# A change to a kernel

A Trainium2 kernel in raw Bass. Each change is traced through the code before it is run; then its result is given, and at the end why.

## The inputs

From the reference program:

~~~python
kernel_name = 'mk_prb_d1_jaxref_r4_178328'
_drawn_inputs = setup_inputs
def setup_inputs(seed: int=0):
    np.random.seed(seed)
    _w = jnp.asarray
    def _L0_attn_setup():
        import jax, jax.numpy as jnp
        import numpy as np
        B, T, C = (64, 64, 256)
        N_HEAD, HEAD_SIZE, KV_RANK = (16, 64, 128)
        BLOCK_SIZE = 64
        key = jax.random.key(seed)
        ks = jax.random.split(key, 5)
        HD = N_HEAD * HEAD_SIZE
        def init(k, shape):
            fan_in = shape[0]
            bound = 1.0 / np.sqrt(fan_in)
            return jax.random.uniform(k, shape, jnp.float32, -bound, bound)
        return {'x': jax.random.normal(ks[0], (B, T, C), jnp.float32), 'w_kv_down': init(ks[1], (C, KV_RANK)), 'w_kv_up': init(ks[2], (KV_RANK, 2 * HD)), 'w_q': init(ks[3], (C, HD)), 'w_out': init(ks[4], (HD, C))}
    _L0_attn_in = _L0_attn_setup()
    def _L0_ffn_setup():
        import jax, jax.numpy as jnp
        import numpy as np
        H = 256
        I = 128
        E = 8
        K = 2
        SI = I * 2
        B, S = (2, 256)
        def _mlp(x, gw, uw, dw):
            return jax.nn.silu(x @ gw.T) * (x @ uw.T) @ dw.T
        key = jax.random.key(seed)
        ks = jax.random.split(key, 9)
        s = 0.02
        return {'x': jax.random.normal(ks[0], (B, S, H), jnp.float32), 'gate_w': jax.random.normal(ks[1], (E, H), jnp.float32) * s, 'lb_bias': jnp.zeros((E,), jnp.float32), 'expert_gate_w': jax.random.normal(ks[2], (E, I, H), jnp.float32) * s, 'expert_up_w': jax.random.normal(ks[3], (E, I, H), jnp.float32) * s, 'expert_down_w': jax.random.normal(ks[4], (E, H, I), jnp.float32) * s, 'shared_gate_w': jax.random.normal(ks[5], (SI, H), jnp.float32) * s, 'shared_up_w': jax.random.normal(ks[6], (SI, H), jnp.float32) * s, 'shared_down_w': jax.random.normal(ks[7], (H, SI), jnp.float32) * s}
    _L0_ffn_in = _L0_ffn_setup()
    _d = {'L0_attn_x': _L0_attn_in['x'], 'L0_attn_w_kv_down': _L0_attn_in['w_kv_down'], 'L0_attn_w_kv_up': _L0_attn_in['w_kv_up'], 'L0_attn_w_q': _L0_attn_in['w_q'], 'L0_attn_w_out': _L0_attn_in['w_out'], 'L0_ffn_gate_w': _L0_ffn_in['gate_w'], 'L0_ffn_lb_bias': _L0_ffn_in['lb_bias'], 'L0_ffn_expert_gate_w': _L0_ffn_in['expert_gate_w'], 'L0_ffn_expert_up_w': _L0_ffn_in['expert_up_w'], 'L0_ffn_expert_down_w': _L0_ffn_in['expert_down_w'], 'L0_ffn_shared_gate_w': _L0_ffn_in['shared_gate_w'], 'L0_ffn_shared_up_w': _L0_ffn_in['shared_up_w'], 'L0_ffn_shared_down_w': _L0_ffn_in['shared_down_w']}
    _x0 = _d['L0_attn_x']
    _d['L0_attn_x'] = jax.random.normal(jax.random.fold_in(jax.random.key(seed), 1), (8, 512, 256), dtype=_x0.dtype)
    del _x0
    return _d
def setup_inputs(seed=0):
    import zlib
    import numpy as np
    out = dict(_drawn_inputs(seed))
    spreads = {'L0_ffn_lb_bias': (0.0, 0.8)}
    factors = {'L0_attn_w_q': 32.606,
     'L0_ffn_gate_w': 7.838,
     'L0_ffn_expert_gate_w': 6.781,
     'L0_ffn_expert_up_w': 6.696,
     'L0_ffn_expert_down_w': 6.707,
     'L0_ffn_shared_gate_w': 3.38,
     'L0_ffn_shared_up_w': 3.345,
     'L0_ffn_shared_down_w': 3.349,
     'L0_attn_w_kv_down': 4.183,
     'L0_attn_w_kv_up': 3.732,
     'L0_attn_w_out': 3.748}
    for name, (base, spread) in spreads.items():
        noise = np.random.default_rng([zlib.crc32(name.encode()), seed]).standard_normal(out[name].shape)
        drawn = base * np.exp(spread * noise) if base else spread * noise
        out[name] = jnp.asarray(drawn.astype(out[name].dtype))
    for name, factor in factors.items():
        out[name] = (out[name] * factor).astype(out[name].dtype)
    return out
~~~

## The kernel

This version passes the check below. Parts that the changes do not touch are left out, as marked.

~~~python
from contextlib import ExitStack
import concourse.bass as bass
from concourse import mybir
F32 = mybir.dt.float32
F32R = mybir.dt.float32r
BF16 = mybir.dt.bfloat16
U32 = mybir.dt.uint32
ALU = mybir.AluOpType
ACT = mybir.ActivationFunctionType
AX = mybir.AxisListType
NBATCH = 8
T = 512
C = 256
NH = 16
NE = 8
NW = NE + 2
EPS = 1e-5
MB = 512
NBLK = 23
TOKENS = NBATCH * T
NHT = NBATCH * NH
PT_AT = [0, 512, 1152, 1024]
PT_Z = 896
PT_W = 1408
P_AT = [0, 128, 384, 768]
SPLIT_ORDER = [NE, NE + 1] + list(range(NE))
ROUTE_SUMS = 23
ROUTE_GAP = 12
ROUTE_OPS = 60
class Waits:
    def __init__(self, engine):
        self.engine = engine
        self.made = {}
    def wait_ge(self, sem, value):
        if value > self.made.get(id(sem), 0):
            self.made[id(sem)] = value
            self.engine.wait_ge(sem, value)
def work_order():
    ticks = [[]]
    def put(*piece):
        ticks[-1].append(piece)
    def tick(n=1):
        for _ in range(n):
            ticks.append([])
    jobs, timed_jobs, items, groups = {}, {}, [], []
    def at_time(start, *piece):
        timed_jobs.setdefault(int(start // 1), []).append((start % 1, piece))
    def at(s, *piece):
        jobs.setdefault(s, []).append(piece)
    for i in range(NW):
# ... lines 51 to 53 left out
    for b in range(NBATCH):
        s = 16 * b
        if b:
            at(s - 5 if b > 1 else s - 4, "xs_load", b)
        at_time(s - 3 if b else s - 4, "latent", b)
        at(s + 4, "acc_load", b)
    at(-4, "split_w", "k")
    at(-3, "split_w", "v")
    for P in range(NHT // 2):
        at_time(2 * P - 3 + (-0.2 if P else -1), "query", P)
        at_time(2 * P - 3 + (0.2 if P else 0), "key", P)
    for Gr in range(NHT // 4):
        at(4 * Gr - 2, "value", Gr, 0)
        at(4 * Gr - 1, "value", Gr, 1)
    def norm_jobs(b):
        at(b, "norm_rows", b, 0)
        at(b, "norm_rows", b, 1)
        at(b, "gate_columns", b - 1)
# ... lines 72 to 86 left out
    plan.sort(key=lambda x: x[0])
# ... lines 88 to 138 left out
    for s in range(min(list(jobs) + list(timed_jobs)), last + 1):
        steps = []
        if s >= NHT - 1:
            tick(8)
        if -1 <= s < NHT - 1:
            steps += [("scores", s + 1, j) for j in range(3)]
        if 1 <= s <= NHT:
            steps.append(("attend", s - 1))
        if 0 <= s < NHT:
# ... lines 148 to 154 left out
        fill.sort(key=lambda x: x[0])
        for i, piece in enumerate(steps):
# ... lines 157 to 178 left out
def attention_moe_kernel(nc, x, w_q, w_kvd, w_kvu, w_out, gate_w, lb_bias, w_moe, consts, out):
    ctx = ExitStack()
    with ctx:
        def sb(name, shape, dt=F32):
            return ctx.enter_context(nc.sbuf_tensor(name, shape, dt))
        def new_sem(name):
            return ctx.enter_context(nc.semaphore("s_" + name))
# ... lines 186 to 197 left out
        xg = sb("xg", [128, 2, 2, 512], F32R)
        lat = sb("lat", [128, 2, 512], F32R)
        vv = sb("vv", [128, 2, 4, 4, 128], F32R)
        qk = sb("qk", [128, 2, 2, 512], F32R)
        stk = sb("stk", [128, 2, 2, 3, 512], F32R)
        pp = sb("pp", [128, 2, 1280])
        ptH = sb("ptH", [128, PT_W], F32R)
        ptL = sb("ptL", [128, PT_W], F32R)
        rb = sb("rb", [128, 512])
# ... lines 207 to 210 left out
        hf = sb("hf", [128, 2, 512])
        hh = sb("hh", [128, 3, 2, 512], F32R)
        ident = sb("ident", [128, 128])
        identb = sb("identb", [128, 128], BF16)
        maskb = sb("maskb", [128, 256], BF16)
        gw = sb("gw", [128, 2, 8])
        gwH = sb("gwH", [128, 2, 8], F32R)
        gwL = sb("gwL", [128, 2, 8], F32R)
# ... lines 219 to 222 left out
        ve = sb("ve", [128, 4])
        half = sb("half", [128, 4])
        rstd = sb("rstd", [128, 4])
        nmax = sb("nmax", [128, 2, 4])
        rs = sb("rs", [128, 4, 8])
        rr = sb("rr", [128, 4, 8])
        rx = sb("rx", [128, 512])
# ... lines 230 to 236 left out
        PS = [ctx.enter_context(nc.psum_tensor(f"PS{i}", [128, 512], F32)) for i in range(8)]
        xs_d = nc.dram_tensor("xs_scratch", [NBATCH, 128, 2048], F32)
        wm_d = nc.dram_tensor("wm_scratch", [NW * 128, 1536], F32)
        xn_d = nc.dram_tensor("xn_scratch", [TOKENS, C], F32)
        id_d = nc.dram_tensor("id_scratch", [NBLK * MB, 1], F32)
        y_d = nc.dram_tensor("y_scratch", [NBLK * MB, C], F32)
        part_d = nc.dram_tensor("part_scratch", [TOKENS, C], F32)
        d_xin = [new_sem(f"d_xin{i}") for i in range(2)]
        d_ident, d_mask, d_gw, d_lb, d_kc, d_idz = (new_sem("d_" + n) for n in ("ident", "mask", "gw", "lb", "kc", "idz"))
# ... lines 246 to 250 left out
        d_tri, d_ids, d_idl = new_sem("d_tri"), new_sem("d_ids"), new_sem("d_idl")
        d_wmraw = new_sem("d_wmraw")
        d_wmd = [new_sem(f"d_wmd{i}") for i in range(2)]
        d_stk = [[new_sem(f"d_stk{i}{h}") for h in range(2)] for i in range(2)]
        d_acc = [new_sem(f"d_acc{i}") for i in range(2)]
        d_ring_s = [new_sem(f"d_ring_s{i}") for i in range(3)]
        d_ring_r = [new_sem(f"d_ring_r{i}") for i in range(3)]
# ... lines 258 to 263 left out
        p_S, p_T, p_rb, p_PV, p_out, p_bt, p_gu, p_dn = (
            new_sem("p_" + n) for n in ("S", "T", "rb", "PV", "out", "bt", "gu", "dn"))
        a_whi, a_xth, a_lgr, a_sig, a_lat, a_q, a_k, a_v, a_exp, a_pt, a_rb, a_yb, a_yh, a_wo = (
            new_sem("a_" + n) for n in ("whi", "xth", "lgr", "sig", "lat", "q", "k", "v", "exp", "pt", "rb", "yb", "yh",
                                        "wo"))
        a_wm, a_bt, a_tanh, a_hh, a_ys = (new_sem("a_" + n) for n in ("wm", "bt", "tanh", "hh", "ys"))
        v_cst, v_wlo, v_st, v_mv, v_xn, v_xtl, v_lg, v_ro, v_tot, v_tokens, v_lat, v_q, v_k, v_v = (
            new_sem("v_" + n) for n in ("cst", "wlo", "st", "mv", "xn", "xtl", "lg", "ro", "tot", "tokens", "lat", "q",
                                        "k", "v"))
        v_max, v_pt, v_rr, v_rx, v_ya, v_wo, v_wm, v_bt, v_sg, v_h, v_add, v_fx = (
            new_sem("v_" + n) for n in ("max", "pt", "rr", "rx", "ya", "wo", "wm", "bt", "sg", "h", "add", "fx"))
# ... lines 275 to 277 left out
        def walk():
            for i in range(len(ticks)):
                for lag in range(12, -1, -1):
                    if i >= lag:
                        for piece in ticks[i - lag]:
                            yield (lag, piece[0]) + tuple(piece[1:]) + (0,) * (3 - len(piece))
# ... lines 284 to 291 left out
        whi_at = {n: i + 1 for i, n in enumerate(("d", "q0", "q1", "k", "v"))}
# ... lines 293 to 298 left out
        def last_add(b):
            return max(fixed[b, 0], fixed[b, 1])
        def split_done(i):
            q = SPLIT_ORDER.index(i)
            return d_wmd[q % 2], 16 * (q // 2 + 1)
        def down_done(k):
            return 2 * group_of[k] + 2
        released_by = {
            "scores": lambda n, j: (a_exp, 4 * n + (2, 3, 4)[j]),
            "transposes": lambda n, j: (v_pt, 3 * n + j + 1),
            "norm_rows": lambda b, c: (v_xtl, 2 * b + c + 1),
            "gate_logits": lambda b, _: (a_lgr, b + 1),
# ... lines 311 to 325 left out
        takers = []
        for t in ticks:
            for piece in t:
                if piece[0] == "totals":
                    takers += [("totals", 0, 0), ("totals", 1, 0)]
                elif piece[0] in released_by:
                    takers.append((tuple(piece) + (0, 0))[:3])
        place = {piece: i for i, piece in enumerate(takers)}
        def bank(*piece):
            return PS[place[piece] % 8]
        def released(*piece):
            i = place[piece]
            if i < 8:
                return g_cst, 1
            before = takers[i - 8]
            return released_by[before[0]](*before[1:])
# ... lines 342 to 359 left out
        ROUTE = ["s", "w", "c0", "c1", "A", "tot", "pos", "tri"]
        yr = xg[:, :, :, :].rearrange("p a c n -> p (a c n)").bitcast(F32)
        def rv(name, n=256):
            i = 1024 + 256 * ROUTE.index(name)
            return acc_flat[:, i:i + n]
        def rv3(name):
            return rv(name).rearrange("p (t e) -> p t e", e=8)
        def wr_flat(i):
            return wr_all[:, 2048 * i:2048 * i + 2048]
        def x_in(b):
            return acc[:, 1 + b % 2, :, :]
        def xT_part(b, c):
            if b < 1:
                return xs[:, 0, c, :], xs[:, 1, c, :]
            w = wr_flat(b % 2)
            return w[:, c * 512:c * 512 + 512], w[:, 1024 + c * 512:1536 + c * 512]
        def xs_ready(b):
            return (v_xtl, 2) if b < 1 else (d_xs, 16 * b)
        def out_w(c):
            s = slice(c * 1024, c * 1024 + 1024)
            return (w_out[:, s],) + tuple(a[:, :, :].rearrange("p c n -> p (c n)")[:, s] for a in (woH, woL))
        def rows128(d):
            return d.rearrange("(t p) c -> p t c", p=128)
        def tile2(g):
            return g[:, :].rearrange("p (t n) -> p t n", t=2)
        def S_tiles(j):
            return (0, 1) if j == 0 else (j + 1,)
        def f32(a):
            return a.bitcast(F32)
        def sync_program(e):
            w = Waits(e)
            e.dma_start(x_in(0), rows128(x[0])).then_inc(d_xin[0], 16)
            e.dma_start(ident[:, :], consts[:, 0:128]).then_inc(d_ident, 16)
            e.dma_start(hf[:, 0, 0:256], consts[:, 128:384]).then_inc(d_mask, 16)
            e.dma_start(gw[:, :, :], gate_w).then_inc(d_gw, 16)
            e.dma_start(lb[:, :], lb_bias).then_inc(d_lb, 16)
            e.dma_start(kc[:, :], consts[:, 384:520]).then_inc(d_kc, 16)
            for name in ("d", "q0", "q1", "k", "v"):
                if name == "q0":
# ... lines 399 to 404 left out
            def moe_load(q):
                if q:
                    w.wait_ge(v_wm, q)
                else:
                    w.wait_ge(v_wlo, whi_at["v"])
                e.dma_start(xr_w, w_moe[SPLIT_ORDER[q]]).then_inc(d_wmraw, 16)
            for lag, kind, i, j in walk():
# ... lines 412 to 428 left out
                elif kind == "routing" and lag == 0:
                    w.wait_ge(v_lg, NBATCH)
                    w.wait_ge(p_xt, 2 * NBATCH)
                    for b in (NBATCH - 2, NBATCH - 1):
                        w.wait_ge(d_xn[b % 2], 16 * (b // 2 + 1))
                    e.dma_start(rv("tri", 128), consts[:, 520:648]).then_inc(d_tri, 16)
                elif kind == "tokens_load" and lag == 0:
                    w.wait_ge(d_ids, 16 * 64)
# ... lines 437 to 444 left out
                    e.dma_start(wm_d[r:r + 128, :], f32(hh_all[:, 1536 * s:1536 * s + 1536])).then_inc(d_wmd[s], 16)
                    if i + 1 < NW:
                        moe_load(i + 1)
                elif kind == "key" and lag == 4:
                    w.wait_ge(a_q, i + 1)
                    w.wait_ge(v_q, i + 1)
                    w.wait_ge(a_k, i + 1)
                    w.wait_ge(v_k, i + 1)
                    if i >= 2:
                        w.wait_ge(p_S, 4 * (2 * (i - 2) + 1) + 4)
                    for h in range(2):
                        d = stk[:, i % 2, h, :, :]
                        s = slice(64 * h, 64 * h + 64)
                        e.dma_start(f32(d[0:64, 0:2, :]), f32(qk[s, 0, :, :])).then_inc(d_stk[i % 2][h], 16)
                        e.dma_start(f32(d[64:128, 0:2, :]), f32(qk[s, 1, :, :])).then_inc(d_stk[i % 2][h], 16)
                        e.dma_start(f32(d[0:64, 2, :]), f32(qk[s, 1, 1, :])).then_inc(d_stk[i % 2][h], 16)
                        e.dma_start(f32(d[64:128, 2, :]), f32(qk[s, 0, 1, :])).then_inc(d_stk[i % 2][h], 16)
                elif kind == "acc_load" and lag == 0:
                    if i >= 2:
                        w.wait_ge(d_store[i % 2], 16 * (i // 2))
# ... lines 465 to 502 left out
                elif kind == "w_out" and lag == 0:
                    if i:
                        w.wait_ge(v_wo, 1)
                    else:
                        w.wait_ge(v_wlo, whi_at["k"])
                    e.dma_start(acc[:, 0, :, :].rearrange("p t n -> p (t n)"), out_w(i)[0]).then_inc(d_wout, 16)
            w.wait_ge(d_fstore, 16 * 5)
            w.wait_ge(d_store[0], 16 * 4)
            w.wait_ge(d_store[1], 16 * 4)
        def tensor_program(e):
            w = Waits(e)
            def three(o, pairs, first=True, last=True):
                for i, (aH, aL, bH, bL) in enumerate(pairs):
                    e.matmul(o, aH, bH, start=first and i == 0, stop=False)
                    e.matmul(o, aH, bL, start=False, stop=False)
                    done = e.matmul(o, aL, bH, start=False, stop=last and i == len(pairs) - 1)
                return done
            for lag, kind, i, j in walk():
                if lag:
                    continue
                if kind in released_by and kind != "totals":
                    g = bank(kind, i, j)
                    free = released(kind, i, j)
                if kind == "scores":
                    P, h = divmod(i, 2)
                    d = stk[:, P % 2, h, :, :]
                    kk, q1, q2 = d[:, 0, :], d[:, 1, :], d[:, 2, :]
                    w.wait_ge(d_stk[P % 2][h], 64 * (P // 2 + 1))
                    w.wait_ge(v_cst, 4)
                    w.wait_ge(*free)
                    for t in S_tiles(j):
                        n = max(256, 128 * (t + 1))
                        at = 256 if t == 1 else 0
                        o = g[:, at:at + n]
                        q = slice(128 * t, 128 * t + 128)
                        m = (g[:, at:at + 256], maskb[:, :]) if t == 0 else (g[:, at + 128 * t:at + 128 * t + 128],
                                                                            maskb[:, 0:128])
                        e.matmul(o, q1[:, q], kk[:, 0:n], start=True, stop=False)
                        e.matmul(o, q2[:, q], kk[:, 0:n], start=False, stop=False)
                        e.matmul(m[0], identb[:, :], m[1], start=False, stop=True).then_inc(p_S, 1)
                elif kind == "transposes":
                    w.wait_ge(*free)
                    for kt, q0, at in ([(j, j, 0)] if j < 2 else [(3, 3, 0), (2, 2, 128)]):
                        for t in range(q0, 4):
                            w.wait_ge(a_exp, 4 * i + t + 1)
                            o = g[:, at + 128 * (t - q0):at + 128 * (t - q0) + 128]
                            done = e.transpose(o, pp[:, i % 2, P_AT[t] + 128 * kt:P_AT[t] + 128 * kt + 128], ident[:, :])
                    done.then_inc(p_T, 1)
                elif kind == "attend":
                    Gr = i // 4
                    w.wait_ge(v_v, 2 * Gr + 2)
                    w.wait_ge(v_pt, 3 * i + 1)
                    w.wait_ge(*free)
                    for kt in range(4):
                        w.wait_ge(v_pt, 3 * i + min(kt, 2) + 1)
                        q0, at, n = ((0, 0, 512), (128, 512, 384), (256, 1152, 256), (256, 896, 256))[kt]
                        for m in (ptH, ptL):
                            done = e.matmul(g[:, q0:q0 + n], vv[:, Gr % 2, kt, i % 4, :], m[:, at:at + n],
                                            start=kt == 0 and m is ptH, stop=kt == 3 and m is ptL)
                    done.then_inc(p_PV, 1)
                elif kind == "recip_rows":
                    w.wait_ge(v_rx, i + 1)
                    w.wait_ge(*free)
                    for t in range(4):
                        s = slice(128 * t, 128 * t + 128)
                        done = e.transpose(g[:, s], rx[:, s], ident[:, :])
                    done.then_inc(p_rb, 1)
                elif kind == "query":
                    b, p = divmod(i, 8)
                    s = slice(p * 128, p * 128 + 128)
                    w.wait_ge(*xs_ready(b))
                    w.wait_ge(v_wlo, whi_at["q1"])
                    w.wait_ge(*free)
                    three(g[:, :], [(wqH[:, c, s], wqL[:, c, s], xs[:, 0, c, :], xs[:, 1, c, :])
                                    for c in range(2)]).then_inc(p_q, 1)
                elif kind == "key":
                    b, p = divmod(i, 8)
                    s = slice(p * 128, p * 128 + 128)
                    w.wait_ge(v_lat, b + 1)
                    w.wait_ge(v_wlo, whi_at["k"])
                    w.wait_ge(*free)
                    three(g[:, :], [(wkH[:, s], wkL[:, s], lat[:, 0, :], lat[:, 1, :])]).then_inc(p_k, 1)
                elif kind == "value":
# ... lines 586 to 674 left out
        def scalar_program(e):
            w = Waits(e)
            def copy(o, i):
                return e.activation(o, i, ACT.Copy)
            for lag, kind, i, j in walk():
                if kind == "split_w" and lag == 0:
                    raw, _, oH, _ = raw_w[i]
                    w.wait_ge(d_wraw[i], 16)
                    copy(oH, raw).then_inc(a_whi, 1)
                elif kind == "w_out" and lag == 12:
                    w.wait_ge(d_wout, 16 * i + 16)
                    copy(out_w(i)[1], acc[:, 0, :, :].rearrange("p t n -> p (t n)")).then_inc(a_wo, 1)
                elif kind == "split_moe" and lag == 5:
                    s = i % 2
                    w.wait_ge(d_wmraw, 16 * i + 16)
                    if i >= 2:
                        w.wait_ge(d_wmd[s], 16 * (i // 2))
                    copy(hh_all[:, 1536 * s:1536 * s + 768], xr_w).then_inc(a_wm, 1)
                elif kind == "norm_rows" and lag == 0:
                    w.wait_ge(p_xt, 2 * i + j + 1)
                    if i >= 3:
                        w.wait_ge(d_xsd[i % 2], 16 * ((i - 2 + 1) // 2) if i % 2 else 16 * ((i - 2) // 2))
                        w.wait_ge(p_lgt, i - 1)
                    copy(xT_part(i, j)[0], bank(kind, i, j)[:, :]).then_inc(a_xth, 1)
                elif kind == "gate_logits" and lag == 0:
                    w.wait_ge(p_lgt, i + 1)
                    if i:
                        w.wait_ge(p_lgc, i)
                    copy(hf[0:8, 1, :], bank(kind, i, j)[0:8, :]).then_inc(a_lgr, 1)
                elif kind == "routing" and lag == 0:
                    w.wait_ge(v_lg, NBATCH)
                    w.wait_ge(p_xt, 2 * NBATCH)
                    for b in (NBATCH - 2, NBATCH - 1):
                        w.wait_ge(d_xn[b % 2], 16 * (b // 2 + 1))
                    e.activation(rv("s"), lgf, ACT.Exp, scale=-1.0).then_inc(a_sig, 1)
                elif kind == "latent" and lag == 0:
                    w.wait_ge(p_lat, i + 1)
                    if i:
                        w.wait_ge(p_k, 8 * i)
                        w.wait_ge(p_v, 8 * i)
                    copy(lat[:, 0, :], bank(kind, i, j)[:, :]).then_inc(a_lat, 1)
                elif kind == "query" and lag == 0:
                    w.wait_ge(p_q, i + 1)
                    if i:
                        w.wait_ge(d_stk[(i - 1) % 2][0], 64 * ((i - 1) // 2 + 1))
                        w.wait_ge(d_stk[(i - 1) % 2][1], 64 * ((i - 1) // 2 + 1))
                    copy(qk[:, 0, 1, :], bank(kind, i, j)[:, :]).then_inc(a_q, 1)
                elif kind == "key" and lag == 0:
                    w.wait_ge(p_k, i + 1)
                    if i:
                        w.wait_ge(d_stk[(i - 1) % 2][0], 64 * ((i - 1) // 2 + 1))
                        w.wait_ge(d_stk[(i - 1) % 2][1], 64 * ((i - 1) // 2 + 1))
                    e.activation(qk[:, 0, 0, :], bank(kind, i, j)[:, :], ACT.Copy, scale=0.125).then_inc(a_k, 1)
                elif kind == "value" and lag == 0:
                    w.wait_ge(p_v, 2 * i + j + 1)
                    if i >= 2:
                        w.wait_ge(p_PV, 4 * (i - 2) + 4)
                    copy(vv[:, i % 2, 2 * j:2 * j + 2, :, 0:64],
                         bank(kind, i, j)[:, :].rearrange("p (t h n) -> p t h n", t=2, h=4)).then_inc(a_v, 1)
                elif kind == "scores" and lag == 2:
                    P, h = divmod(i, 2)
                    g = bank(kind, i, j)
                    w.wait_ge(v_max, 3 * i + j + 1)
                    for t in S_tiles(j):
                        n = 128 * (t + 1)
                        at = 256 if t == 1 else 0
                        if i >= 2:
                            w.wait_ge(p_T, 3 * (i - 2) + min(t, 2) + 1)
                        else:
                            w.wait_ge(v_wlo, whi_at["q1"])
                        if i >= 8:
                            w.wait_ge(v_rr, P - 3)
                        e.activation(pp[:, i % 2, P_AT[t]:P_AT[t] + n], g[:, at:at + n], ACT.Exp,
                                     bias=nmax[:, i % 2, t:t + 1],
                                     accum_out=rs[:, P % 4, 2 * t + h:2 * t + h + 1]).then_inc(a_exp, 1)
                elif kind == "transposes" and lag == 0:
                    at, n = ((0, 512), (512, 384), (1024, 384))[j]
                    w.wait_ge(p_T, 3 * i + j + 1)
                    if i:
                        w.wait_ge(p_PV, i)
                    else:
                        w.wait_ge(g_cst, 4)
                    copy(ptH[:, at:at + n], bank(kind, i, j)[:, 0:n]).then_inc(a_pt, 1)
                elif kind == "recip_rows" and lag == 0:
                    w.wait_ge(p_rb, i + 1)
                    if i:
                        w.wait_ge(g_y, i)
                    copy(rb[:, :], bank(kind, i, j)[:, :]).then_inc(a_rb, 1)
                elif kind == "attend" and lag == 0:
                    P, h = divmod(i, 2)
                    w.wait_ge(p_PV, i + 1)
                    if P:
                        w.wait_ge(g_yl, P)
                    copy(yf[64 * h:64 * h + 64, :], bank(kind, i, j)[64:128, :]).then_inc(a_yb, 1)
                elif kind == "attend" and lag == 5 and i % 2:
                    P = i // 2
                    w.wait_ge(g_y, P + 1)
                    if P >= 2:
                        w.wait_ge(p_out, 2 * (P // 2))
                    copy(yy[:, P % 2, 0, :], yf[:, :]).then_inc(a_yh, 1)
                elif kind == "block_rows" and lag == 0:
                    w.wait_ge(p_bt, 2 * i + j + 1)
                    if i:
                        w.wait_ge(p_gu, 2 * routed_item[i - 1] + 2)
                    copy(xg[:, 0, j, :], bank(kind, i, j)[:, :]).then_inc(a_bt, 1)
                elif kind == "gate_up" and lag == 0 and j == 0:
                    w.wait_ge(p_gu, 2 * i + 1)
                    if i >= 2:
                        w.wait_ge(g_hl, i - 1)
                    else:
                        w.wait_ge(p_lgc, NBATCH)
                    e.activation(hf[:, i % 2, :], bank(kind, i, j)[:, :], ACT.Tanh, scale=0.5).then_inc(a_tanh, 1)
                elif kind == "gate_up" and lag == 4 and j == 1:
                    w.wait_ge(v_h, i + 1)
# ... lines 789 to 804 left out
            def own():
                if count[0]:
                    w.wait_ge(v_ro, count[0])
                count[0] += 1
            def tt(o, a, b, op):
                own()
                e.tensor_tensor(o, a, b, op).then_inc(v_ro, 1)
            def ts(o, a, s1, s2, op1, op2=None):
                own()
                if op2 is None:
                    e.tensor_scalar(o, a, s1, None, op1).then_inc(v_ro, 1)
                else:
                    e.tensor_scalar(o, a, s1, s2, op1, op2).then_inc(v_ro, 1)
            def reduce(o, a, op):
                own()
                e.tensor_reduce(o, a, AX.X, op).then_inc(v_ro, 1)
            def recip(o):
                own()
                e.reciprocal(o, o).then_inc(v_ro, 1)
            def cp(o, a):
                own()
                e.tensor_copy(o, a).then_inc(v_ro, 1)
            def bm(m):
                return m[:, :].unsqueeze(2).to_broadcast([128, 32, 8])
            def bt(m):
                return m.unsqueeze(1).to_broadcast([128, 32, 8])
# ... lines 831 to 937 left out
        def vector_program(e):
            w = Waits(e)
            route = route_ops(e, w)
            def low(o, a, hi):
                return e.tensor_tensor(o, a, f32(hi), ALU.subtract)
            w.wait_ge(d_gw, 16)
            e.tensor_copy(gwH[:, :, :], gw[:, :, :]).then_inc(v_cst, 1)
            w.wait_ge(v_cst, 1)
            low(gwL[:, :, :], gw[:, :, :], gwH[:, :, :]).then_inc(v_cst, 1)
            w.wait_ge(d_ident, 16)
            e.tensor_copy(identb[:, :], ident[:, :]).then_inc(v_cst, 1)
            w.wait_ge(d_mask, 16)
            e.tensor_copy(maskb[:, :], hf[:, 0, 0:256]).then_inc(v_cst, 1)
            for lag, kind, i, j in walk():
                if kind == "norm_stats" and lag == 0:
                    a = x_in(i)
# ... lines 954 to 964 left out
                elif kind == "norm_scale" and lag == 0:
                    a = x_in(i)
                    w.wait_ge(g_rstd, i + 1)
                    for t in range(4):
                        e.tensor_scalar(a[:, t, :], a[:, t, :], mv[:, t, 0:1], rstd[:, t:t + 1], ALU.subtract,
                                        ALU.mult).then_inc(v_xn, 1)
                elif kind == "split_w" and lag == 0:
                    raw, _, oH, oL = raw_w[i]
                    w.wait_ge(a_whi, whi_at[i])
                    low(oL, raw, oH).then_inc(v_wlo, 1)
                elif kind == "w_out" and lag == 12:
                    w.wait_ge(a_wo, i + 1)
                    low(out_w(i)[2], acc[:, 0, :, :].rearrange("p t n -> p (t n)"), out_w(i)[1]).then_inc(v_wo, 1)
                elif kind == "split_moe" and lag == 6:
                    s = i % 2
# ... lines 980 to 982 left out
                elif kind == "norm_rows" and lag == 1:
                    oH, oL = xT_part(i, j)
                    w.wait_ge(a_xth, 2 * i + j + 1)
                    low(oL, bank(kind, i, j)[:, :], oH).then_inc(v_xtl, 1)
                elif kind == "gate_columns" and lag == 0:
                    w.wait_ge(p_lgc, i + 1)
# ... lines 989 to 1007 left out
                elif kind == "latent" and lag == 1:
                    w.wait_ge(a_lat, i + 1)
                    low(lat[:, 1, :], bank(kind, i, j)[:, :], lat[:, 0, :]).then_inc(v_lat, 1)
                elif kind == "query" and lag == 3:
                    w.wait_ge(a_q, i + 1)
                    low(qk[:, 1, 1, :], bank(kind, i, j)[:, :], qk[:, 0, 1, :]).then_inc(v_q, 1)
                elif kind == "key" and lag == 3:
                    w.wait_ge(a_k, i + 1)
                    e.scalar_tensor_tensor(qk[:, 1, 0, :], bank(kind, i, j)[:, :], 0.125, f32(qk[:, 0, 0, :]), ALU.mult,
                                           ALU.subtract).then_inc(v_k, 1)
                elif kind == "value" and lag == 3:
                    w.wait_ge(a_v, 2 * i + j + 1)
                    low(vv[:, i % 2, 2 * j:2 * j + 2, :, 64:128],
                        bank(kind, i, j)[:, :].rearrange("p (t h n) -> p t h n", t=2, h=4),
                        vv[:, i % 2, 2 * j:2 * j + 2, :, 0:64]).then_inc(v_v, 1)
                elif kind == "scores" and lag == 0:
                    g = bank(kind, i, j)
                    if i >= 2:
                        w.wait_ge(a_exp, 4 * (i - 2) + S_tiles(j)[-1] + 1)
                    w.wait_ge(p_S, 4 * i + S_tiles(j)[-1] + 1)
                    if j == 0:
                        e.tensor_reduce(nmax[:, i % 2, 0:2], g[:, :].rearrange("p (t k) -> p t k", t=2), AX.X, ALU.max,
                                        negate=True).then_inc(v_max, 1)
                    else:
                        e.tensor_reduce(nmax[:, i % 2, j + 1:j + 2], g[:, 0:128 * (j + 2)], AX.X, ALU.max,
                                        negate=True).then_inc(v_max, 1)
                elif kind == "transposes" and lag == 2:
                    at, n = ((0, 512), (512, 384), (1024, 384))[j]
                    w.wait_ge(a_pt, 3 * i + j + 1)
                    low(ptL[:, at:at + n], bank(kind, i, j)[:, 0:n], ptH[:, at:at + n]).then_inc(v_pt, 1)
                elif kind == "recip" and lag == 0:
                    w.wait_ge(a_exp, 8 * i + 8)
                    if i >= 4:
                        w.wait_ge(v_rx, i - 3)
                    e.reciprocal(rr[:, i % 4, :], rs[:, i % 4, :]).then_inc(v_rr, 1)
                    w.wait_ge(v_rr, i + 1)
                    if i:
                        w.wait_ge(p_rb, i)
                    else:
                        w.wait_ge(v_wlo, whi_at["d"])
                    e.tensor_copy(rx[:, :].rearrange("p (a n) -> p a n", a=8),
                                  rr[:, i % 4, :].unsqueeze(2).to_broadcast([128, 8, 64])).then_inc(v_rx, 1)
# ... lines 1050 to 1067 left out
                elif kind == "block_rows" and lag == 2:
                    w.wait_ge(a_bt, 2 * i + j + 1)
                    low(xg[:, 1, j, :], bank(kind, i, j)[:, :], xg[:, 0, j, :]).then_inc(v_bt, 1)
                elif kind == "gate_up" and lag == 2 and j == 0:
                    t = hf[:, i % 2, :]
# ... lines 1073 to 1097 left out
        def gpsimd_program(e):
# ... lines 1099 to 1103 left out
            for lag, kind, i, j in walk():
# ... lines 1105 to 1161 left out
                elif kind == "attend" and lag == 3 and i % 2:
                    P = i // 2
# ... lines 1164 to 1166 left out
                elif kind == "attend" and lag == 6 and i % 2:
                    P = i // 2
# ... lines 1169 to 1173 left out
        def _(eng):
            sync_program(eng)
        @block.scalar
        def _(eng):
            scalar_program(eng)
        @block.vector
        def _(eng):
            vector_program(eng)
        @block.gpsimd
        def _(eng):
            gpsimd_program(eng)
        @block.tensor
        def _(eng):
            tensor_program(eng)
def kernel(**inputs):
# ... lines 1189 to 1192 left out
    def rows(w, n):
        return np.ascontiguousarray(w.reshape(n, 128, -1).transpose(1, 0, 2).reshape(128, -1))
# ... lines 1195 to 1201 left out
    consts = np.zeros((128, 648), np.float32)
# ... lines 1203 to 1211 left out
    arrays = {
# ... lines 1213 to 1218 left out
        "lb_bias": np.tile(a["L0_ffn_lb_bias"][None, :], (128, 1)),
# ... lines 1220 to 1224 left out
    args = [nc.dram_tensor(k, v.shape, mybir.dt.from_np(v.dtype), kind="ExternalInput").ap() for k, v in arrays.items()]
    args.append(nc.dram_tensor("out_0", (NBATCH, T, C), F32, kind="ExternalOutput").ap())
# ... lines 1227 to 1230 left out
~~~

## The check

Each version is built for the chip and then run in the instruction-level simulator with its race detector on. The run must end, and the outputs must be finite and agree with the reference within bounds. A version can fail by a data race, a semaphore race, a deadlock, NaN or inf, wrong values, a read of memory that it has not written, or a refusal by the build. The simulator fills memory that was never written with NaN and refuses most reads of bytes that still belong to an earlier tile.

## Change 1, to the kernel above

~~~diff
--- before.py
+++ after.py
@@ -60,8 +60,8 @@
     at(-4, "split_w", "k")
     at(-3, "split_w", "v")
     for P in range(NHT // 2):
-        at_time(2 * P - 3 + (-0.2 if P else -1), "query", P)
-        at_time(2 * P - 3 + (0.2 if P else 0), "key", P)
+        at_time(2 * P - 3 + (-0.6 if P else -1), "query", P)
+        at_time(2 * P - 3 + (-0.2 if P else 0), "key", P)
     for Gr in range(NHT // 4):
         at(4 * Gr - 2, "value", Gr, 0)
         at(4 * Gr - 1, "value", Gr, 1)
@@ -140,8 +140,8 @@
         steps = []
         if s >= NHT - 1:
             tick(8)
-        if -1 <= s < NHT - 1:
-            steps += [("scores", s + 1, j) for j in range(3)]
+        if -2 <= s < NHT - 2:
+            steps += [("scores", s // 2 + 1, j) for j in ((2,) if s % 2 else (0, 1))]
         if 1 <= s <= NHT:
             steps.append(("attend", s - 1))
         if 0 <= s < NHT:
@@ -198,9 +198,8 @@
         xg = sb("xg", [128, 2, 2, 512], F32R)
         lat = sb("lat", [128, 2, 512], F32R)
         vv = sb("vv", [128, 2, 4, 4, 128], F32R)
-        qk = sb("qk", [128, 2, 2, 512], F32R)
-        stk = sb("stk", [128, 2, 2, 3, 512], F32R)
-        pp = sb("pp", [128, 2, 1280])
+        qk = sb("qk", [128, 2, 2, 2, 512], F32R)
+        pp = sb("pp", [128, 4, 1280])
         ptH = sb("ptH", [128, PT_W], F32R)
         ptL = sb("ptL", [128, PT_W], F32R)
         rb = sb("rb", [128, 512])
@@ -211,8 +210,8 @@
         hf = sb("hf", [128, 2, 512])
         hh = sb("hh", [128, 3, 2, 512], F32R)
         ident = sb("ident", [128, 128])
-        identb = sb("identb", [128, 128], BF16)
-        maskb = sb("maskb", [128, 256], BF16)
+        identb = sb("identb", [128, 2, 128], BF16)
+        maskb = sb("maskb", [128, 2, 256], BF16)
         gw = sb("gw", [128, 2, 8])
         gwH = sb("gwH", [128, 2, 8], F32R)
         gwL = sb("gwL", [128, 2, 8], F32R)
@@ -223,7 +222,7 @@
         ve = sb("ve", [128, 4])
         half = sb("half", [128, 4])
         rstd = sb("rstd", [128, 4])
-        nmax = sb("nmax", [128, 2, 4])
+        nmax = sb("nmax", [128, 4, 4])
         rs = sb("rs", [128, 4, 8])
         rr = sb("rr", [128, 4, 8])
         rx = sb("rx", [128, 512])
@@ -251,7 +250,6 @@
         d_tri, d_ids, d_idl = new_sem("d_tri"), new_sem("d_ids"), new_sem("d_idl")
         d_wmraw = new_sem("d_wmraw")
         d_wmd = [new_sem(f"d_wmd{i}") for i in range(2)]
-        d_stk = [[new_sem(f"d_stk{i}{h}") for h in range(2)] for i in range(2)]
         d_acc = [new_sem(f"d_acc{i}") for i in range(2)]
         d_ring_s = [new_sem(f"d_ring_s{i}") for i in range(3)]
         d_ring_r = [new_sem(f"d_ring_r{i}") for i in range(3)]
@@ -304,7 +302,7 @@
         def down_done(k):
             return 2 * group_of[k] + 2
         released_by = {
-            "scores": lambda n, j: (a_exp, 4 * n + (2, 3, 4)[j]),
+            "scores": lambda P, jh: (a_exp, 8 * P + (2, 4, 5, 6, 7, 8)[jh]),
             "transposes": lambda n, j: (v_pt, 3 * n + j + 1),
             "norm_rows": lambda b, c: (v_xtl, 2 * b + c + 1),
             "gate_logits": lambda b, _: (a_lgr, b + 1),
@@ -328,6 +326,8 @@
             for piece in t:
                 if piece[0] == "totals":
                     takers += [("totals", 0, 0), ("totals", 1, 0)]
+                elif piece[0] == "scores":
+                    takers += [("scores", piece[1], 2 * piece[2]), ("scores", piece[1], 2 * piece[2] + 1)]
                 elif piece[0] in released_by:
                     takers.append((tuple(piece) + (0, 0))[:3])
         place = {piece: i for i, piece in enumerate(takers)}
@@ -384,13 +384,18 @@
             return g[:, :].rearrange("p (t n) -> p t n", t=2)
         def S_tiles(j):
             return (0, 1) if j == 0 else (j + 1,)
+        def exps(n, t):
+            P, h = divmod(n, 2)
+            return 8 * P + (1 + 2 * h, 2 + 2 * h, 5 + h, 7 + h)[t]
         def f32(a):
             return a.bitcast(F32)
         def sync_program(e):
             w = Waits(e)
             e.dma_start(x_in(0), rows128(x[0])).then_inc(d_xin[0], 16)
             e.dma_start(ident[:, :], consts[:, 0:128]).then_inc(d_ident, 16)
-            e.dma_start(hf[:, 0, 0:256], consts[:, 128:384]).then_inc(d_mask, 16)
+            e.dma_start(hf[:, 0, 0:384], consts[:, 0:384]).then_inc(d_mask, 16)
+            e.dma_start(hf[0:64, 1, 0:384], consts[64:128, 0:384]).then_inc(d_mask, 16)
+            e.dma_start(hf[64:128, 1, 0:384], consts[0:64, 0:384]).then_inc(d_mask, 16)
             e.dma_start(gw[:, :, :], gate_w).then_inc(d_gw, 16)
             e.dma_start(lb[:, :], lb_bias).then_inc(d_lb, 16)
             e.dma_start(kc[:, :], consts[:, 384:520]).then_inc(d_kc, 16)
@@ -445,20 +450,6 @@
                     e.dma_start(wm_d[r:r + 128, :], f32(hh_all[:, 1536 * s:1536 * s + 1536])).then_inc(d_wmd[s], 16)
                     if i + 1 < NW:
                         moe_load(i + 1)
-                elif kind == "key" and lag == 4:
-                    w.wait_ge(a_q, i + 1)
-                    w.wait_ge(v_q, i + 1)
-                    w.wait_ge(a_k, i + 1)
-                    w.wait_ge(v_k, i + 1)
-                    if i >= 2:
-                        w.wait_ge(p_S, 4 * (2 * (i - 2) + 1) + 4)
-                    for h in range(2):
-                        d = stk[:, i % 2, h, :, :]
-                        s = slice(64 * h, 64 * h + 64)
-                        e.dma_start(f32(d[0:64, 0:2, :]), f32(qk[s, 0, :, :])).then_inc(d_stk[i % 2][h], 16)
-                        e.dma_start(f32(d[64:128, 0:2, :]), f32(qk[s, 1, :, :])).then_inc(d_stk[i % 2][h], 16)
-                        e.dma_start(f32(d[0:64, 2, :]), f32(qk[s, 1, 1, :])).then_inc(d_stk[i % 2][h], 16)
-                        e.dma_start(f32(d[64:128, 2, :]), f32(qk[s, 0, 1, :])).then_inc(d_stk[i % 2][h], 16)
                 elif kind == "acc_load" and lag == 0:
                     if i >= 2:
                         w.wait_ge(d_store[i % 2], 16 * (i // 2))
@@ -520,33 +511,41 @@
             for lag, kind, i, j in walk():
                 if lag:
                     continue
-                if kind in released_by and kind != "totals":
+                if kind in released_by and kind not in ("totals", "scores"):
                     g = bank(kind, i, j)
                     free = released(kind, i, j)
                 if kind == "scores":
-                    P, h = divmod(i, 2)
-                    d = stk[:, P % 2, h, :, :]
-                    kk, q1, q2 = d[:, 0, :], d[:, 1, :], d[:, 2, :]
-                    w.wait_ge(d_stk[P % 2][h], 64 * (P // 2 + 1))
+                    w.wait_ge(v_q, i + 1)
+                    w.wait_ge(v_k, i + 1)
                     w.wait_ge(v_cst, 4)
-                    w.wait_ge(*free)
+                    banks = [bank(kind, i, 2 * j + h) for h in range(2)]
+                    for h in range(2):
+                        w.wait_ge(*released(kind, i, 2 * j + h))
+                    kH, qH = qk[:, i % 2, 0, 0, :], qk[:, i % 2, 0, 1, :]
+                    kL, qL = qk[:, i % 2, 1, 0, :], qk[:, i % 2, 1, 1, :]
                     for t in S_tiles(j):
                         n = max(256, 128 * (t + 1))
                         at = 256 if t == 1 else 0
-                        o = g[:, at:at + n]
                         q = slice(128 * t, 128 * t + 128)
-                        m = (g[:, at:at + 256], maskb[:, :]) if t == 0 else (g[:, at + 128 * t:at + 128 * t + 128],
-                                                                            maskb[:, 0:128])
-                        e.matmul(o, q1[:, q], kk[:, 0:n], start=True, stop=False)
-                        e.matmul(o, q2[:, q], kk[:, 0:n], start=False, stop=False)
-                        e.matmul(m[0], identb[:, :], m[1], start=False, stop=True).then_inc(p_S, 1)
+                        for a, m, first in ((qH, kH, True), (qH, kL, False), (qL, kH, False)):
+                            for h in range(2):
+                                r = slice(64 * h, 64 * h + 64)
+                                e.matmul(banks[h][:, at:at + n], a[r, q], m[r, 0:n], start=first, stop=False)
+                        m0, mn = (at, 256) if t == 0 else (at + 128 * t, 128)
+                        for u in range(2):
+                            for h in range(2):
+                                r = slice(64 * h, 64 * h + 64)
+                                done = e.matmul(banks[h][:, m0:m0 + mn], identb[r, u, :], maskb[r, u, 0:mn], start=False,
+                                                stop=u == 1)
+                                if u == 1 and t == S_tiles(j)[-1]:
+                                    done.then_inc(p_S, 1)
                 elif kind == "transposes":
                     w.wait_ge(*free)
                     for kt, q0, at in ([(j, j, 0)] if j < 2 else [(3, 3, 0), (2, 2, 128)]):
                         for t in range(q0, 4):
-                            w.wait_ge(a_exp, 4 * i + t + 1)
+                            w.wait_ge(a_exp, exps(i, t))
                             o = g[:, at + 128 * (t - q0):at + 128 * (t - q0) + 128]
-                            done = e.transpose(o, pp[:, i % 2, P_AT[t] + 128 * kt:P_AT[t] + 128 * kt + 128], ident[:, :])
+                            done = e.transpose(o, pp[:, i % 4, P_AT[t] + 128 * kt:P_AT[t] + 128 * kt + 128], ident[:, :])
                     done.then_inc(p_T, 1)
                 elif kind == "attend":
                     Gr = i // 4
@@ -715,16 +714,14 @@
                     copy(lat[:, 0, :], bank(kind, i, j)[:, :]).then_inc(a_lat, 1)
                 elif kind == "query" and lag == 0:
                     w.wait_ge(p_q, i + 1)
-                    if i:
-                        w.wait_ge(d_stk[(i - 1) % 2][0], 64 * ((i - 1) // 2 + 1))
-                        w.wait_ge(d_stk[(i - 1) % 2][1], 64 * ((i - 1) // 2 + 1))
-                    copy(qk[:, 0, 1, :], bank(kind, i, j)[:, :]).then_inc(a_q, 1)
+                    if i >= 2:
+                        w.wait_ge(p_S, 6 * (i - 1))
+                    copy(qk[:, i % 2, 0, 1, :], bank(kind, i, j)[:, :]).then_inc(a_q, 1)
                 elif kind == "key" and lag == 0:
                     w.wait_ge(p_k, i + 1)
-                    if i:
-                        w.wait_ge(d_stk[(i - 1) % 2][0], 64 * ((i - 1) // 2 + 1))
-                        w.wait_ge(d_stk[(i - 1) % 2][1], 64 * ((i - 1) // 2 + 1))
-                    e.activation(qk[:, 0, 0, :], bank(kind, i, j)[:, :], ACT.Copy, scale=0.125).then_inc(a_k, 1)
+                    if i >= 2:
+                        w.wait_ge(p_S, 6 * (i - 1))
+                    e.activation(qk[:, i % 2, 0, 0, :], bank(kind, i, j)[:, :], ACT.Copy, scale=0.125).then_inc(a_k, 1)
                 elif kind == "value" and lag == 0:
                     w.wait_ge(p_v, 2 * i + j + 1)
                     if i >= 2:
@@ -732,21 +729,22 @@
                     copy(vv[:, i % 2, 2 * j:2 * j + 2, :, 0:64],
                          bank(kind, i, j)[:, :].rearrange("p (t h n) -> p t h n", t=2, h=4)).then_inc(a_v, 1)
                 elif kind == "scores" and lag == 2:
-                    P, h = divmod(i, 2)
-                    g = bank(kind, i, j)
-                    w.wait_ge(v_max, 3 * i + j + 1)
-                    for t in S_tiles(j):
-                        n = 128 * (t + 1)
-                        at = 256 if t == 1 else 0
-                        if i >= 2:
-                            w.wait_ge(p_T, 3 * (i - 2) + min(t, 2) + 1)
-                        else:
-                            w.wait_ge(v_wlo, whi_at["q1"])
-                        if i >= 8:
-                            w.wait_ge(v_rr, P - 3)
-                        e.activation(pp[:, i % 2, P_AT[t]:P_AT[t] + n], g[:, at:at + n], ACT.Exp,
-                                     bias=nmax[:, i % 2, t:t + 1],
-                                     accum_out=rs[:, P % 4, 2 * t + h:2 * t + h + 1]).then_inc(a_exp, 1)
+                    for h in range(2):
+                        g = bank(kind, i, 2 * j + h)
+                        w.wait_ge(v_max, 6 * i + 2 * j + h + 1)
+                        for t in S_tiles(j):
+                            n = 128 * (t + 1)
+                            at = 256 if t == 1 else 0
+                            b = 2 * (i % 2) + h
+                            if i >= 2:
+                                w.wait_ge(p_T, 3 * (2 * (i - 2) + h) + min(t, 2) + 1)
+                            else:
+                                w.wait_ge(v_wlo, whi_at["q1"])
+                            if i >= 4:
+                                w.wait_ge(v_rr, i - 3)
+                            e.activation(pp[:, b, P_AT[t]:P_AT[t] + n], g[:, at:at + n], ACT.Exp,
+                                         bias=nmax[:, b, t:t + 1],
+                                         accum_out=rs[:, i % 4, 2 * t + h:2 * t + h + 1]).then_inc(a_exp, 1)
                 elif kind == "transposes" and lag == 0:
                     at, n = ((0, 512), (512, 384), (1024, 384))[j]
                     w.wait_ge(p_T, 3 * i + j + 1)
@@ -944,10 +942,9 @@
             e.tensor_copy(gwH[:, :, :], gw[:, :, :]).then_inc(v_cst, 1)
             w.wait_ge(v_cst, 1)
             low(gwL[:, :, :], gw[:, :, :], gwH[:, :, :]).then_inc(v_cst, 1)
-            w.wait_ge(d_ident, 16)
-            e.tensor_copy(identb[:, :], ident[:, :]).then_inc(v_cst, 1)
-            w.wait_ge(d_mask, 16)
-            e.tensor_copy(maskb[:, :], hf[:, 0, 0:256]).then_inc(v_cst, 1)
+            w.wait_ge(d_mask, 48)
+            e.tensor_copy(identb[:, :, :], hf[:, :, 0:128]).then_inc(v_cst, 1)
+            e.tensor_copy(maskb[:, :, :], hf[:, :, 128:384]).then_inc(v_cst, 1)
             for lag, kind, i, j in walk():
                 if kind == "norm_stats" and lag == 0:
                     a = x_in(i)
@@ -1010,27 +1007,29 @@
                     low(lat[:, 1, :], bank(kind, i, j)[:, :], lat[:, 0, :]).then_inc(v_lat, 1)
                 elif kind == "query" and lag == 3:
                     w.wait_ge(a_q, i + 1)
-                    low(qk[:, 1, 1, :], bank(kind, i, j)[:, :], qk[:, 0, 1, :]).then_inc(v_q, 1)
+                    low(qk[:, i % 2, 1, 1, :], bank(kind, i, j)[:, :], qk[:, i % 2, 0, 1, :]).then_inc(v_q, 1)
                 elif kind == "key" and lag == 3:
                     w.wait_ge(a_k, i + 1)
-                    e.scalar_tensor_tensor(qk[:, 1, 0, :], bank(kind, i, j)[:, :], 0.125, f32(qk[:, 0, 0, :]), ALU.mult,
-                                           ALU.subtract).then_inc(v_k, 1)
+                    e.scalar_tensor_tensor(qk[:, i % 2, 1, 0, :], bank(kind, i, j)[:, :], 0.125, f32(qk[:, i % 2, 0, 0, :]),
+                                           ALU.mult, ALU.subtract).then_inc(v_k, 1)
                 elif kind == "value" and lag == 3:
                     w.wait_ge(a_v, 2 * i + j + 1)
                     low(vv[:, i % 2, 2 * j:2 * j + 2, :, 64:128],
                         bank(kind, i, j)[:, :].rearrange("p (t h n) -> p t h n", t=2, h=4),
                         vv[:, i % 2, 2 * j:2 * j + 2, :, 0:64]).then_inc(v_v, 1)
                 elif kind == "scores" and lag == 0:
-                    g = bank(kind, i, j)
-                    if i >= 2:
-                        w.wait_ge(a_exp, 4 * (i - 2) + S_tiles(j)[-1] + 1)
-                    w.wait_ge(p_S, 4 * i + S_tiles(j)[-1] + 1)
-                    if j == 0:
-                        e.tensor_reduce(nmax[:, i % 2, 0:2], g[:, :].rearrange("p (t k) -> p t k", t=2), AX.X, ALU.max,
-                                        negate=True).then_inc(v_max, 1)
-                    else:
-                        e.tensor_reduce(nmax[:, i % 2, j + 1:j + 2], g[:, 0:128 * (j + 2)], AX.X, ALU.max,
-                                        negate=True).then_inc(v_max, 1)
+                    for h in range(2):
+                        g = bank(kind, i, 2 * j + h)
+                        b = 2 * (i % 2) + h
+                        if i >= 2:
+                            w.wait_ge(a_exp, exps(2 * (i - 2) + h, S_tiles(j)[-1]))
+                        w.wait_ge(p_S, 6 * i + 2 * j + h + 1)
+                        if j == 0:
+                            e.tensor_reduce(nmax[:, b, 0:2], g[:, :].rearrange("p (t k) -> p t k", t=2), AX.X, ALU.max,
+                                            negate=True).then_inc(v_max, 1)
+                        else:
+                            e.tensor_reduce(nmax[:, b, j + 1:j + 2], g[:, 0:128 * (j + 2)], AX.X, ALU.max,
+                                            negate=True).then_inc(v_max, 1)
                 elif kind == "transposes" and lag == 2:
                     at, n = ((0, 512), (512, 384), (1024, 384))[j]
                     w.wait_ge(a_pt, 3 * i + j + 1)
~~~

### Trace

1. The hunks, in order.
- `work_order`: query moves to time 2P-3.6 and key to 2P-3.2 for P>0. Scores are issued per pair, with j 0 and 1 at even s and j 2 at odd s.
- Buffers: `qk` gains a slot dimension, `stk` goes, and `pp` has four slots. `identb` and `maskb` get two halves, and `nmax` has four rows.
- Semaphores: `d_stk` goes.
- Banks: `released_by["scores"]` is rewritten, and each scores piece takes two banks. `exps` is new.
- Sync: three `d_mask` loads fill `hf`, and the four stacking DMAs go.
- Tensor: scores become K=64 products on partitions 0:64 and 64:128. Transposes use `exps` and `pp` slot i%4.
- Scalar: query and key write `qk[:, i % 2]` after `p_S`. Exps run per pair.
- Vector: one `d_mask` wait of 48 replaces the `d_ident` and `d_mask` waits. The q and k lows and the maxima are re-indexed.

2. Scores coverage. The condition is `-2 <= s < NHT - 2`, with pair `s // 2 + 1`. At s=-2 the pair is 0 with j 0,1. At s=-1, -1//2+1=0 with j 2. At s=12 the pair is 7 with j 0,1. At s=125 the pair is 63 with j 2. All 64 pairs appear with all three j.

3. Score counters. Tensor increments `p_S` only for `u == 1 and t == S_tiles(j)[-1]`, once per h, so 6 per pair. Vector waits for `6 * i + 2 * j + h + 1`, which matches the issue order of h=0 then h=1. The Trainium skill's TensorE page says matmuls start and complete in program order, row-tiled ones too. `v_max` is also 6 per pair, and scalar's wait matches. The `a_exp` order is h0 t0,t1 (1,2), h1 t0,t1 (3,4), t2 (5,6), t3 (7,8). `exps` gives 1+2h, 2+2h, 5+h, 7+h, and the release table gives 2,4,5,6,7,8. All agree.

4. Arithmetic of the mask. Slot u=0 holds identity rows in place; u=1 holds the halves exchanged by `hf[0:64, 1, ...]` from `consts[64:128, ...]` and the reverse. For h=0, u=0 adds mask rows 0-63 and u=1 adds rows 64-127. For h=1 the two are exchanged. Each output row gets its mask once. The t=0 mask spans columns 0:256; for t=1, m0=384 and mn=128, inside the bank. The three products qH·kH, qH·kL and qL·kH over 64 rows are what the stacked form computed.

5. Do the two row tiles meet in one PSUM bank? Takers for 2j and 2j+1 are adjacent, so their places differ modulo 8. h=0 writes one bank and h=1 the other. The row-tile hazard is absent here. In each bank the t=0 group ends before the t=1 start, so clearing the bits loses nothing.

6. Reuse of `qk`. Scalar query i waits for `p_S` at 6(i-1), so pairs 0 to i-2 are done, pair i-2 being the last user of slot i%2. For i=2 the wait is 6. In the schedule, pair i-2 ends at s=2i-5, while query i is at s=2i-4, so tensor reaches the scores first. Vector's low writes follow `a_q` or `a_k`, which come after that wait.

7. Reuse of `pp`. Slot 2(i%2)+h equals n%4 for n=2i+h. The writer waits for `p_T` of head 2(i-2)+h, the last reader of that slot. `nmax` is guarded by `exps` of the same earlier head. `rs` slot i%4 waits for `v_rr` i-3, reciprocal i-4. These hold.

8. The removed `d_ident` wait. `identb` now comes from `hf`, covered by `d_mask` at 48. The fp32 `ident` is still read by transposes, which print no wait for it. The first reader, the norm_rows transposes, is in left-out tensor lines, so whether it waits for `d_ident` itself stays open. The added `hf[:, 1]` bytes are next written by gate_logits on scalar, after `p_lgt`, whose tensor lines are also left out.

9. Space. `qk` grows 8192 bytes and `pp` 10240, while `identb`, `maskb` and `nmax` add 800. `stk` frees 24576, so the total falls.

10. Does the moved key still follow everything it needs? Tensor's key reads `lat` after `w.wait_ge(v_lat, b + 1)` with `b, p = divmod(i, 8)`. The latent job is placed by the unchanged `at_time(s - 3 if b else s - 4, "latent", b)`, s=16b. For b=0, latent is at -4 and key 0 at -3, so the order is right. For P=1 to 7 latent 0 is long issued.

11. Now P=8, b=1. Key time is 2*8-3-0.2 = 12.8, and `int(start // 1)` files it under s=12. Latent 1 has time 13, filed under s=13. Formerly the key was at 13.2, just after latent 1. The printed loop runs s upward from the minimum, so the key at 12 enters the ticks before latent at 13. Lines 148 to 154, which collect the jobs of a step, are left out; the printed placement shows no later move of a key past the next step.

12. Following the wait. Tensor walks pieces in tick order and acts at lag 0. At key 8 it waits for `v_lat` to reach 2. Vector gives the second `v_lat` at latent 1, after `w.wait_ge(a_lat, i + 1)`, which is 2. Scalar gives the second `a_lat` after `w.wait_ge(p_lat, i + 1)`, again 2. `p_lat` signals the latent product, and latent 1 sits behind key 8 in tensor's own stream. Tensor is stopped in front of the matmul whose result it awaits. No other printed line raises `v_lat`, and the cycle does not depend on timing.

13. Query 8 at 12.4 needs only `xs_ready(1)`, which is `d_xs` at 16, raised by sync's xs_load at s=12. The query does not wait for `v_lat` at 2, so it does not share this cycle. The same inversion recurs for b=2 (key 28.8, latent 29) and each later batch.

14. Weighing. Scores counters, bank parity, masks and slot reuse hold. The `ident` ordering is possible trouble resting on unseen lines, and would show earlier if it exists. The key before its latent at batch 1 is certain on every schedule given the printed times. The forecast is a hang: tensor on `v_lat` 2, scalar and vector behind it.

Verdict before the run: it deadlocks (chance of passing: 5 in 100).

### Result

The version deadlocked.

~~~text
DeadlockException: Deadlock detected!
simulate(): machine quiescent with 12 timeline(s) still parked — deadlock:
  Core 0: PE waits for DVE, DVE waits for PE.
  Core 0: PE is stuck at I-9697 (EventSemaphore, just before kernel.py:507): s_v_lat (Sem187) is 1 and must be >= 2. DVE I-4419 (TensorTensor, kernel.py:940) would add 1, but comes 6 instructions after I-4408, where DVE is stuck; 6 more instructions would add to it.
  Core 0: DVE is stuck at I-4408 (EventSemaphore, just before kernel.py:1066): s_p_dn (Sem157) is 0 and must be >= 1. PE I-9718 (Matmult, kernel.py:509) would add 1, but comes 19 instructions after I-9697, where PE is stuck; 61 more instructions would add to it.
  Core 0: PL is stuck at I-7439 (RegisterMove, just before kernel.py:1126): s_p_dn (Sem157) is 0 and must be >= 2. PE I-9718 (Matmult, kernel.py:509) would add 1, but comes 19 instructions after I-9697, where PE is stuck; 61 more instructions would add to it.
  Core 0: ACT is stuck at I-792 (Activation, kernel.py:724): s_p_k (Sem148) is 8 and must be >= 9. PE I-9700 (Matmult, kernel.py:509) would add 1, but comes 3 instructions after I-9697, where PE is stuck; 55 more instructions would add to it.
  C
~~~

## Trying a fix

Steps 11 and 12 found this. PE's wait for s_v_lat 2, with s_v_lat at 1, is key 8's; ACT at s_p_k 8 of 9 confirms it. DVE's and PL's s_p_dn waits follow. Latent must precede key in every later batch.

~~~diff
--- before.py
+++ after.py
@@ -56,5 +56,5 @@
         if b:
             at(s - 5 if b > 1 else s - 4, "xs_load", b)
-        at_time(s - 3 if b else s - 4, "latent", b)
+        at_time(s - 3.5 if b else s - 4, "latent", b)
         at(s + 4, "acc_load", b)
     at(-4, "split_w", "k")
~~~

Latent 1 moves to 12.5, between query 8 at 12.4 and key 8 at 12.8; later batches follow suit. The old batch's last key is at 10.8 and its last value at 11, so overwriting lat stays possible. The gap should exceed one tick, but the placement lines are left out. Bank order and the xs_load of batch 1, also at 12, are the remaining risks. No count or buffer changes. Chance of passing: 74 in 100.

The patched version passed the check.

The patched version passed, so latent 1 at 12.5 is issued ahead of key 8 at 12.8; it was not run on a chip. The patch cures the order. It moves only the later batches' latents, by half a step, and keeps the change's query, key and paired scores. The try's gap of more than one tick rests on left-out placement lines; the run shows only that the gap suffices.

## Why change 1 failed

The deciding rule comes from the code and the message: each engine's stream stops at an unmet wait, so a product must not be issued behind its own consumer. Before the change, key 8's time 13.2 came after the latent's 13, which protected it. A chip would hang too: the Trainium skill's hang page lists unsatisfiable semaphore waits as a cause.

The trace in hindsight. The trace's forecast was right. Step 11 decided it by comparing 12.8 with 13, and step 12 followed it to the `v_lat` wait. Step 12 closes the cycle through `p_lat` and `a_lat`; the message closes it through `p_dn`, with DVE parked earlier. Both have the same root.

Step 13 is false in "needs only `xs_ready(1)`": query 8 also waits for its bank. Its `v_wlo` line emits no new wait, because `Waits` skips a count that query 0 already waited for.

Step 4 is false in saying that the three products are what the stacked form computed. There `q1` against `kk` gave qH·kH and qL·kL, and `q2` against `kk` gave qL·kH and qH·kL, so the change drops qL·kL. The patched version drops it too and stays within the bounds.

Step 11 relied on left-out lines for job collection, and step 8 left the first reader of `ident` open. The patched version keeps the removal of the `d_ident` wait before `identb` and passes, which settles that doubt for the simulator only.

To carry over. When a job is moved earlier in a generated schedule, recompute at each batch boundary the step of its producer as well, and check that the producer is still issued first on every engine that both share.
